# Moving the per-batch group-norm scalar chain from the Vector engine to the Scalar engine

A Trainium2 kernel in raw Bass, reviewed for correctness before it was run.

## The reference

~~~python
import numpy as np
import jax
import jax.numpy as jnp
def _softmax(x, axis=-1):
    return jax.nn.softmax(x, axis=axis)
def _gelu(x):
    return jax.nn.gelu(x, approximate=True)
def _silu(x):
    return jax.nn.silu(x)
def _sigmoid(x):
    return jax.nn.sigmoid(x)
def _layernorm(x, axis=-1, eps=1e-5):
    m = jnp.mean(x, axis=axis, keepdims=True)
    v = jnp.var(x, axis=axis, keepdims=True)
    return (x - m) / jnp.sqrt(v + eps)
def _scatter_add(tgt, idx, src, axis=0):
    return tgt.at[idx].add(src)
def _segment_sum(src, seg, n):
    return jax.ops.segment_sum(src, seg, n)
kernel_name = 'mk_conv_preact_d1_conv_nchw128_108dbe'
def setup_inputs(seed: int = 0):
    np.random.seed(seed)
    _w = jnp.asarray
    def _rec_inputs():
        import jax
        import jax.numpy as jnp
        _gk = jax.random.key(seed)
        x = -7.109e-05 + 0.9999 * jax.random.normal(jax.random.fold_in(_gk, 1), (8, 128, 256, 256), jnp.float32)
        return x
    x = _rec_inputs()
    def _L0_conv_setup():
        import jax, jax.numpy as jnp
        import numpy as np
        EPS = 1e-06
        key = jax.random.key(seed)
        kx, kw, kb = jax.random.split(key, 3)
        C = 128
        x = jax.random.normal(kx, (8, C, 256, 256), dtype=jnp.float32)
        W = jax.random.normal(kw, (C, C), dtype=jnp.float32) * (1.0 / np.sqrt(C))
        b = jax.random.normal(kb, (C,), dtype=jnp.float32) * 0.01
        return {'x': x, 'W': W, 'b': b}
    _L0_conv_all = _L0_conv_setup()
    _L0_conv_in = {k: v for k, v in _L0_conv_all.items() if k in ('W', 'b', )}
    del _L0_conv_all
    return {
        "x": x,
        "L0_conv_W": _L0_conv_in["W"],
        "L0_conv_b": _L0_conv_in["b"],
    }
def reference(x, L0_conv_W, L0_conv_b):
    import jax
    import jax.numpy as jnp
    def _L0_conv_ref(x, W, b):
        import jax, jax.numpy as jnp
        import numpy as np
        EPS = 1e-06
        u = jnp.mean(x, axis=1, keepdims=True)
        var = jnp.var(x, axis=1, keepdims=True, ddof=1)
        s = jnp.sqrt(var)
        n_x = (x - u) / (s + EPS)
        n_x = jnp.einsum('bchw,oc->bohw', n_x, W) + b[None, :, None, None]
        return x * n_x
    def _gn(v, G=32, eps=1e-5):
        B_, C_, H_, W_ = v.shape
        g = v.reshape(B_, G, C_ // G, H_, W_)
        m = jnp.mean(g, axis=(2, 3, 4), keepdims=True)
        s = jnp.var(g, axis=(2, 3, 4), keepdims=True)
        return ((g - m) / jnp.sqrt(s + eps)).reshape(v.shape)
    def _ln_c(v, eps=1e-6):
        m = jnp.mean(v, axis=1, keepdims=True)
        s = jnp.var(v, axis=1, keepdims=True)
        return (v - m) / jnp.sqrt(s + eps)
    def _ln_t(v, eps=1e-5):
        m = jnp.mean(v, axis=-1, keepdims=True)
        s = jnp.var(v, axis=-1, keepdims=True)
        return (v - m) / jnp.sqrt(s + eps)
    def _to_tokens(v):
        B_, C_, H_, W_ = v.shape
        return v.reshape(B_, C_, H_ * W_).transpose(0, 2, 1)
    def _from_tokens(t, like):
        B_, C_, H_, W_ = like.shape
        return t.transpose(0, 2, 1).reshape(B_, C_, H_, W_)
    x = x + _L0_conv_ref(_gn(x), L0_conv_W, L0_conv_b)
    return x
_drawn_inputs = setup_inputs
def setup_inputs(seed=0):
    import zlib
    import numpy as np
    out = dict(_drawn_inputs(seed))
    spreads = {}
    factors = {'L0_conv_b': 8.0}
    for name, (base, spread) in spreads.items():
        noise = np.random.default_rng([zlib.crc32(name.encode()), seed]).standard_normal(out[name].shape)
        drawn = base * np.exp(spread * noise) if base else spread * noise
        out[name] = jnp.asarray(drawn.astype(out[name].dtype))
    for name, factor in factors.items():
        out[name] = (out[name] * factor).astype(out[name].dtype)
    return out
~~~

## The kernel before

This version passed the check below.

~~~python
import numpy as np
import concourse.bass as bass
from concourse import mybir
from contextlib import ExitStack
F32 = mybir.dt.float32
BF16 = mybir.dt.bfloat16
ALU = mybir.AluOpType
ACT = mybir.ActivationFunctionType
AXIS_X = mybir.AxisListType.X
P = 128
GROUPS = 32
GN_EPS = 1e-5
NORM_EPS = 1e-6
TINY = 1e-30
SLOT = 1024
CHUNK = 128
TILES = 4
PARTS = SLOT // (TILES * CHUNK)
SPLIT = 4
ROWS = SPLIT * PARTS
BANK = 512
BUFFERS = 49
KEPT = 33
KEPT_FIRST = 8
KEPT_UNTIL = 42
PIVOT_STEP = 0
STATS_UNTIL = 58
STATS_DVE = 24
FIRST_DVE = 42
CHAIN_STEPS = 3
LAG_VAR = SPLIT
LAG_ROOT, LAG_FIT = LAG_VAR + 1, LAG_VAR + 2
LAG_SPREAD = LAG_VAR + CHAIN_STEPS
LAG_FACTOR = LAG_SPREAD + 1
LAG_OUT = LAG_SPREAD + 2
LAG_STORE = LAG_SPREAD + 3
NORM_LEAD = 1
LEAD = 3
STATS_LEAD = 2
STORE_STEPS = 1
DROP_STEPS = 2
LOAD_GAP = 0.62
CONST_COLS = {"group_avg": P, "sum_rows": ROWS * 32, "rows_bc": 1, "rows_c": 1, "norm_eps": 1}
def constants(channels):
    per = channels // GROUPS
    row = np.arange(P)
    piece = row % 32 // ROWS
    parts = {
        "group_avg": (row[:, None] // per == row[None] // per) / per,
        "sum_rows": np.tile(np.arange(32)[None] % ROWS == np.arange(ROWS)[:, None], (P, 1, 1)).reshape(P, -1),
        "rows_bc": ((piece == 1) | (piece == 2)).astype(np.float32)[:, None],
        "rows_c": (piece == 2).astype(np.float32)[:, None],
        "norm_eps": np.full((P, 1), NORM_EPS),
    }
    const = np.concatenate([parts[k].astype(np.float32) for k in CONST_COLS], axis=1)
    pick = np.zeros((P, ROWS, TILES), np.float32)
    for k in range(ROWS):
        for t in range(TILES):
            pick[(row // 32 == t) & (row % 32 % ROWS == k) & (piece < 3), k, t] = -0.5
    return const, pick.reshape(P, -1).astype(mybir.dt.np(BF16)), np.eye(P, dtype=np.float32)
def plan_statistics(slots, dve, until, free_phases):
    places = [t for t in range(until) if t % SPLIT in free_phases and t > PIVOT_STEP]
    begun = [(PIVOT_STEP, "dve", [PIVOT_STEP])]
    for d in range(dve - 1):
        step = places[d * len(places) // (dve - 1)]
        begun.append((step, "dve", [step]))
    passes = 2 * (slots - dve)
    at = [PIVOT_STEP + 1 + p * (until - PIVOT_STEP - 1) // passes for p in range(passes)]
    begun += [(at[p] + 0.5, "act", at[p:p + 2]) for p in range(0, passes, 2)]
    begun.sort()
    return Plan(begun)
class Places:
    def __init__(self, slots, kept, streamed, plan):
        self.slots = slots
        self.tenants = [[] for _ in range(BUFFERS)]
        drops = slots - len(kept)
        latest = {("stats", i): begin - STATS_LEAD for i, begin in enumerate(plan.begin)}
        latest.update({("stream", s): s - LEAD for s in streamed})
        begin = self.spaced(latest)
        span = {}
        for i in range(slots):
            if i < drops:
                span["stats", i] = begin["stats", i], plan.steps[i][-1] + DROP_STEPS
            else:
                span["stats", i] = begin["stats", i], slots + kept[i - drops] + LAG_STORE + STORE_STEPS
        for s in streamed:
            span["stream", s] = begin["stream", s], s + LAG_STORE + STORE_STEPS
        self.span = span
        self.buffer = {}
        for k in range(len(kept)):
            self.put(("stats", drops + k), k)
        for s in streamed:
            self.put(("stream", s), min(self.free("stream", s), key=lambda p: self.room(p, ("stream", s))[0]))
        for i in range(drops):
            self.put(("stats", i), max(self.free("stats", i), key=lambda p: min(self.room(p, ("stats", i)))))
        for p in range(BUFFERS):
            self.tenants[p].sort(key=lambda t: span[t][0] % slots)
    def spaced(self, latest):
        order = sorted(latest, key=lambda t: (latest[t], t))
        begin, after = dict(latest), latest[order[0]] + self.slots
        for _ in range(3):
            for tenant in reversed(order):
                begin[tenant] = after = min(latest[tenant], after - LOAD_GAP)
            after += self.slots
        return begin
    def put(self, tenant, p):
        self.buffer[tenant] = p
        self.tenants[p].append(tenant)
    def room(self, p, tenant):
        start, end = self.span[tenant]
        before, after = self.slots, self.slots
        for other in self.tenants[p]:
            o_start, o_end = self.span[other]
            gap = (o_start - start) % self.slots
            after = min(after, gap - (end - start))
            before = min(before, (self.slots - gap) % self.slots - (o_end - o_start))
        return before, after
    def free(self, kind, i):
        found = [p for p in range(BUFFERS) if min(self.room(p, (kind, i))) >= 0]
        assert found, (kind, i, self.span[kind, i])
        return found
    def turn(self, tenant, kind):
        same = sorted((t for t in self.tenants[self.buffer[tenant]] if t[0] == kind), key=lambda t: self.span[t][0])
        return same.index(tenant), len(same)
    def predecessors(self, tenant):
        mine = self.tenants[self.buffer[tenant]]
        at = mine.index(tenant)
        start = self.span[tenant][0]
        for k in range(1, len(mine) + 1):
            other = mine[at - k]
            o_start = self.span[other][0]
            yield other, -int((start - o_start) // self.slots) if other != tenant else 1
class Plan:
    def __init__(self, begun):
        self.engine = [engine for _, engine, _ in begun]
        self.begin = [steps[0] for _, _, steps in begun]
        self.steps = [steps for _, _, steps in begun]
        self.index = [self.engine[:i].count(e) for i, e in enumerate(self.engine)]
        self.bn_slots, self.act_slots = self.engine.count("dve"), self.engine.count("act")
    def at(self, step, engine):
        return [(i, p) for i, steps in enumerate(self.steps) if self.engine[i] == engine
                for p, t in enumerate(steps) if t == step]
def norm_gate_kernel(nc, x, w, bias, const, pick, ident, out):
    batches, _, pixels = x.shape
    slots = pixels // SLOT
    sets = slots // SPLIT
    others = KEPT - KEPT_FIRST
    kept_slots = list(range(KEPT_FIRST)) + [KEPT_FIRST + i * (KEPT_UNTIL - KEPT_FIRST) // others for i in range(others)]
    streamed_slots = [s for s in range(slots) if s not in kept_slots]
    drops = slots - KEPT
    assert slots * SLOT == pixels
    plan = plan_statistics(slots, STATS_DVE, STATS_UNTIL, range(3, SPLIT))
    first_plan = plan_statistics(slots, FIRST_DVE, STATS_UNTIL, range(SPLIT))
    assert len(plan.begin) == len(first_plan.begin) == slots
    places = Places(slots, kept_slots, streamed_slots, plan)
    def bn_before(n):
        return 0 if n == 0 else n * plan.bn_slots + (first_plan.bn_slots - plan.bn_slots)
    def act_before(n):
        if n == 0:
            return 0
        return n * (2 * plan.act_slots) + 2 * (first_plan.act_slots - plan.act_slots)
    with ExitStack() as ctx:
        def sb(name, shape, dt=F32):
            return ctx.enter_context(nc.sbuf_tensor(name, shape, dt))
        def ps(name, shape):
            return ctx.enter_context(nc.psum_tensor(name, shape, F32))
        def sem(name):
            return ctx.enter_context(nc.semaphore(name))
        tiles = sb("tiles", [P, BUFFERS, SLOT])
        squares = sb("squares", [P, 2, SLOT])
        scaled = sb("scaled", [P, 2, SLOT])
        unused = sb("unused", [P, 2, SLOT], mybir.dt.uint8)
        const_sb = sb("const_sb", [P, sum(CONST_COLS.values())])
        pick_sb = sb("pick_sb", [P, ROWS * TILES], BF16)
        w_t = sb("w_t", [P, P])
        bias_sb = sb("bias_sb", [P, 1])
        w_sum = sb("w_sum", [P, 1])
        bn = sb("bn", [P, 2 * plan.bn_slots, 6])
        act_sums = sb("act_sums", [P, 2, max(plan.act_slots, first_plan.act_slots)])
        gn = sb("gn", [P, 16])
        new_scalars = sb("new_scalars", [P, 4])
        norm_scalars = sb("norm_scalars", [P, 2])
        gate_shift = sb("gate_shift", [P, 1])
        out_shift = sb("out_shift", [P, 1])
        sum_sq = sb("sum_sq", [P, CHUNK])
        var = sb("var", [P, CHUNK])
        root = sb("root", [P, CHUNK])
        approx = sb("approx", [P, CHUNK])
        miss = sb("miss", [P, CHUNK])
        piece = sb("piece", [P, CHUNK], BF16)
        pieces = sb("pieces", [P, 2, CHUNK], BF16)
        factor = sum_sq
        sums_ps = ps("sums_ps", [P, 2, BANK // CHUNK, CHUNK])
        small_ps = sums_ps[:, 0, 0, 0:P]
        factor_ps = ps("factor_ps", [P, SLOT])
        proj_ps = ps("proj_ps", [P, 2, SLOT])
        at, col = {}, 0
        for name, n in CONST_COLS.items():
            at[name] = const_sb[:, col:col + n]
            col += n
        w_in = scaled[:, 0, 0:P]
        w_centred = scaled[:, 0, P:2 * P]
        ident_sb = scaled[:, 0, 2 * P:3 * P]
        bn_first = scaled[:, 1, 0:2 * first_plan.bn_slots * 6].rearrange("p (a b) -> p a b", b=6)
        neg_mean, inv_std, mean, gate_new = (new_scalars[:, i:i + 1] for i in range(4))
        consts_loaded = sem("consts_loaded")
        stats_loaded = [sem(f"stats_loaded{p}") for p in range(BUFFERS)]
        stream_loaded = {p: sem(f"stream_loaded{p}") for p in sorted({places.buffer["stream", s] for s in streamed_slots})}
        stored = [sem(f"stored{p}") for p in range(BUFFERS)]
        w_sum_ready = sem("w_sum_ready")
        w_centred_ready = sem("w_centred_ready")
        w_turned = sem("w_turned")
        w_ready = sem("w_ready")
        bn_done = sem("bn_done")
        act_done = sem("act_done")
        gn_step = sem("gn_step")
        group_mean_done = sem("group_mean_done")
        group_var_done = sem("group_var_done")
        gn_root_done = sem("gn_root_done")
        norm_scalars_set = sem("norm_scalars_set")
        gate_shift_set = sem("gate_shift_set")
        out_shift_set = sem("out_shift_set")
        normed = sem("normed")
        squared = sem("squared")
        summed = sem("summed")
        factors_spread = sem("factors_spread")
        scaled_done = sem("scaled_done")
        projected = sem("projected")
        gated = sem("gated")
        finished = sem("finished")
        sum_sq_done = sem("sum_sq_done")
        var_sum_done = sem("var_sum_done")
        var_done = sem("var_done")
        root_done = sem("root_done")
        root_sq_done = sem("root_sq_done")
        root_eps_done = sem("root_eps_done")
        approx_done = sem("approx_done")
        miss_done = sem("miss_done")
        miss_scaled = sem("miss_scaled")
        miss_squared = sem("miss_squared")
        factor_done = sem("factor_done")
        piece_a_done = sem("piece_a_done")
        rest_done = sem("rest_done")
        piece_b_done = sem("piece_b_done")
        pieces_done = sem("pieces_done")
        SUM_SQ_AFTER = 1
        GN_STEPS = 19
        GN_STEP = slots - 5
        def held_by(s):
            return places.buffer[("stats", drops + kept_slots.index(s)) if s in kept_slots else ("stream", s)]
        def place(s):
            return tiles[:, held_by(s), :]
        stores = [[s for s in range(slots) if held_by(s) == p] for p in range(BUFFERS)]
        def steps(own, before, nxt):
            return range(slots if own or nxt else LAG_STORE)
        def behind(step, lag, own, before, nxt=False):
            s = step - lag
            return s % slots if (before if s < 0 else own if s < slots else nxt) else None
        def set_behind(step, lag, b, own, before):
            if (step - lag) % SPLIT or behind(step, lag, own, before) is None:
                return None
            return b * sets + (step - lag) // SPLIT + 1
        def sums_of(s):
            return sums_ps[:, s // SPLIT % 2, 0:2, :]
        def var_ps(s):
            return sums_ps[:, s // SPLIT % 2, 2, :]
        def wait_stats_data(eng, n, i):
            p = places.buffer["stats", i]
            turn, uses = places.turn(("stats", i), "stats")
            eng.wait_ge(stats_loaded[p], (n * uses + turn + 1) * 16)
            return tiles[:, p, :]
        def bn_of(of):
            return bn_first if of is first_plan else bn
        def pivot_of(of):
            return bn_of(of)[:, 0, 1:2]
        def over_periods(period, looks_ahead=False):
            for b in range(-1, batches + 1):
                ahead = {"more": b + 2 < batches} if looks_ahead else {}
                period(b, own=0 <= b < batches, before=b > 0, nxt=b + 1 < batches, **ahead)
        def columns(s):
            return slice(s * SLOT, (s + 1) * SLOT)
        def at_batch(array, b, s):
            return array[b, :, columns(s)]
        block = ctx.enter_context(nc.Block())
        @block.sync
        def _(sp):
            sp.dma_start(const_sb[:, :], const).then_inc(consts_loaded, 16)
            sp.dma_start(pick_sb[:, :], pick).then_inc(consts_loaded, 16)
            sp.dma_start(w_in, w).then_inc(consts_loaded, 16)
            sp.dma_start(ident_sb, ident).then_inc(consts_loaded, 16)
            sp.dma_start(bias_sb[:, :], bias).then_inc(consts_loaded, 16)
            def wait_item_done(n, i):
                of = first_plan if n == 0 else plan
                if of.engine[i] == "dve":
                    sp.wait_ge(bn_done, bn_before(n) + (of.index[i] + 1))
                else:
                    sp.wait_ge(act_done, act_before(n) + 2 * (of.index[i] + 1))
            def wait_buffer_free(tenant, b):
                for (kind, i), back in places.predecessors(tenant):
                    if 0 <= b - back + (kind == "stats") < batches:
                        break
                else:
                    return
                if kind == "stats" and i < drops:
                    wait_item_done(b - back + 1, i)
                else:
                    p = places.buffer[kind, i]
                    s = i if kind == "stream" else kept_slots[i - drops]
                    n = b - back if kind == "stream" else b - back + 1
                    sp.wait_ge(stored[p], (n * len(stores[p]) + stores[p].index(s) + 1) * 16)
            def load(tenant, b):
                kind, i = tenant
                p = places.buffer[tenant]
                wait_buffer_free(tenant, b)
                if kind == "stream":
                    sp.dma_start(tiles[:, p, :], at_batch(x, b, i)).then_inc(stream_loaded[p], 16)
                else:
                    s = streamed_slots[i] if i < drops else kept_slots[i - drops]
                    sp.dma_start(tiles[:, p, :], at_batch(x, b + 1, s)).then_inc(stats_loaded[p], 16)
            order = sorted(places.span, key=lambda t: (places.span[t][0], t))
            def period(b, own, before, nxt, more):
                for tenant in order:
                    start = places.span[tenant][0]
                    if (nxt if tenant[0] == "stats" else own) and (start >= 0 or not own):
                        load(tenant, b)
                for tenant in order:
                    start = places.span[tenant][0]
                    if start < 0 and (more if tenant[0] == "stats" else nxt):
                        load(tenant, b + 1)
            over_periods(period, looks_ahead=True)
            for p in range(BUFFERS):
                sp.wait_ge(stored[p], batches * len(stores[p]) * 16)
        @block.gpsimd
        def _(pool):
            def norm(b, step, s, own):
                batch = b if step + NORM_LEAD < slots else b + 1
                if s == 0:
                    pool.wait_ge(gn_step, (batch + 1) * GN_STEPS)
                    if own:
                        pool.wait_ge(normed, batch * slots)
                    nc.gpsimd.tensor_copy(norm_scalars[:, :], new_scalars[:, 0:2]).then_inc(norm_scalars_set, 1)
                    pool.wait_ge(norm_scalars_set, batch + 1)
                if s in streamed_slots:
                    turn, uses = places.turn(("stream", s), "stream")
                    pool.wait_ge(stream_loaded[held_by(s)], (batch * uses + turn + 1) * 16)
                nc.gpsimd.tensor_scalar(place(s), place(s), norm_scalars[:, 0:1], norm_scalars[:, 1:2],
                                        ALU.add, ALU.mult).then_inc(normed, 1)
            def finish(b, step, s, before):
                if s == 0:
                    if before:
                        pool.wait_ge(finished, b * slots)
                    nc.gpsimd.tensor_copy(out_shift[:, :], mean).then_inc(out_shift_set, 1)
                    pool.wait_ge(out_shift_set, b + 1)
                pool.wait_ge(gated, b * slots + step - LAG_OUT + 1)
                nc.gpsimd.tensor_scalar(place(s), place(s), 1.0, out_shift[:, 0:1],
                                        ALU.mult, ALU.add).then_inc(finished, 1)
            def correct(done):
                pool.wait_ge(approx_done, done)
                pool.wait_ge(miss_done, done)
                nc.gpsimd.tensor_tensor(miss[:, :], miss[:, :], approx[:, :], ALU.mult).then_inc(miss_scaled, 1)
                pool.wait_ge(miss_scaled, done)
                nc.gpsimd.tensor_tensor(miss[:, :], miss[:, :], approx[:, :], ALU.mult).then_inc(miss_squared, 1)
            def split_first(done):
                pool.wait_ge(piece_a_done, done)
                nc.gpsimd.tensor_tensor(factor[:, :], factor[:, :], piece[:, :], ALU.subtract).then_inc(rest_done, 1)
            def split_second(done, step):
                pool.wait_ge(piece_b_done, done)
                nc.gpsimd.tensor_tensor(pieces[:, (step - LAG_FIT) // SPLIT % 2, :], factor[:, :], piece[:, :],
                                        ALU.subtract).then_inc(pieces_done, 1)
            def period(b, own, before, nxt):
                for step in steps(own, before, nxt):
                    root_of = set_behind(step, LAG_ROOT, b, own, before)
                    fit_of = set_behind(step, LAG_FIT, b, own, before)
                    if (s := behind(step, -NORM_LEAD, own, before, nxt)) is not None:
                        norm(b, step, s, own)
                    if fit_of is not None:
                        split_first(fit_of)
                    if root_of is not None:
                        pool.wait_ge(root_sq_done, root_of)
                        nc.gpsimd.tensor_tensor(miss[:, :], var[:, :], miss[:, :], ALU.subtract).then_inc(miss_done, 1)
                        correct(root_of)
                    if (s := behind(step, LAG_OUT, own, before)) is not None:
                        finish(b, step, s, before)
                    if fit_of is not None:
                        split_second(fit_of, step)
            over_periods(period)
        @block.scalar
        def _(act):
            act.wait_ge(consts_loaded, 80)
            def statistics(n, step, of, count):
                for i, which in todo[:count]:
                    data = wait_stats_data(act, n, i)
                    a = of.index[i]
                    if a == 0 and which == 0:
                        act.wait_ge(bn_done, bn_before(n) + 1)
                    done = 2 * a + which
                    if n > 0 or done >= 2:
                        act.wait_ge(act_done, act_before(n) + (done - 1))
                    nc.scalar.activation(unused[:, which, :], data, (ACT.Identity, ACT.Square)[which], bias=pivot_of(of),
                                         scale=-1.0, accum_out=act_sums[:, which, a:a + 1]).then_inc(act_done, 1)
                del todo[:count]
            todo = []
            def period(b, own, before, nxt):
                of = plan if own else first_plan
                for step in steps(own, before, nxt):
                    if nxt:
                        todo.extend(of.at(step, "act"))
                    if own:
                        act.wait_ge(normed, b * slots + step + 1)
                        if before or step >= 2:
                            act.wait_ge(summed, b * slots + step - 1)
                        nc.scalar.activation(squares[:, step % 2, :], place(step), ACT.Square).then_inc(squared, 1)
                    if (done := set_behind(step, LAG_ROOT, b, own, before)) is not None:
                        act.wait_ge(var_done, done)
                        nc.scalar.activation(root[:, :], var[:, :], ACT.Sqrt).then_inc(root_done, 1)
                        act.wait_ge(root_done, done)
                        nc.scalar.add(approx[:, :], root[:, :], at["norm_eps"]).then_inc(root_eps_done, 1)
                        nc.scalar.activation(miss[:, :], root[:, :], ACT.Square).then_inc(root_sq_done, 1)
                    if (done := set_behind(step, LAG_FIT, b, own, before)) is not None:
                        act.wait_ge(factor_done, done)
                        nc.scalar.activation(piece[:, :], factor[:, :], ACT.Identity, scale=at["rows_bc"]).then_inc(piece_a_done, 1)
                        statistics(b + 1, step, of, 1)
                        act.wait_ge(rest_done, done)
                        nc.scalar.activation(piece[:, :], factor[:, :], ACT.Identity, scale=at["rows_c"]).then_inc(piece_b_done, 1)
                    if (done := set_behind(step, LAG_VAR, b, own, before)) is not None:
                        statistics(b + 1, step, of, SUM_SQ_AFTER)
                        act.wait_ge(summed, b * slots + step)
                        nc.scalar.activation(sum_sq[:, :], sums_of(step - LAG_VAR)[:, 0, :], ACT.Square).then_inc(sum_sq_done, 1)
                    statistics(b + 1, step, of, len(todo))
                    if nxt and step == GN_STEP + 3:
                        act.wait_ge(gn_step, (b + 1) * GN_STEPS + 12)
                        nc.scalar.activation(gn[:, 9:10], gn[:, 8:9], ACT.Sqrt).then_inc(gn_root_done, 1)
                    if (s := behind(step, LAG_STORE, own, before)) is not None:
                        act.wait_ge(finished, b * slots + step - LAG_STORE + 1)
                        b_of = b if step >= LAG_STORE else b - 1
                        act.dma_start(at_batch(out, b_of, s), place(s)).then_inc(stored[held_by(s)], 16)
            over_periods(period)
        @block.vector
        def _(dve):
            dve.wait_ge(consts_loaded, 80)
            nc.vector.reduce_sum(w_sum[:, :], w_in, AXIS_X).then_inc(w_sum_ready, 1)
            dve.wait_ge(w_sum_ready, 1)
            nc.vector.tensor_scalar(w_sum[:, :], w_sum[:, :], 1.0 / P, None, ALU.mult).then_inc(w_sum_ready, 1)
            dve.wait_ge(w_sum_ready, 2)
            nc.vector.tensor_scalar(w_centred, w_in, w_sum[:, 0:1], None, ALU.subtract).then_inc(w_centred_ready, 1)
            dve.wait_ge(w_turned, 1)
            nc.vector.tensor_copy(w_t[:, :], small_ps[:, 0:P]).then_inc(w_ready, 1)
            def gn_scalars(n, part, of):
                done = [(0, 9, 11, 12)[part]]
                def then(instruction):
                    done[0] += 1
                    instruction.then_inc(gn_step, 1)
                    dve.wait_ge(gn_step, n * GN_STEPS + done[0])
                def cell(i, m=1):
                    return gn[:, i:i + m]
                if part == 0:
                    total = slots * SLOT
                    bn_part = of.bn_slots / slots
                    dve.wait_ge(bn_done, bn_before(n) + of.bn_slots)
                    then(nc.vector.bn_aggr(cell(0, 2), bn_of(of)[:, 0:2 * of.bn_slots, :].rearrange("p a b -> p (a b)")))
                    dve.wait_ge(act_done, act_before(n) + 2 * of.act_slots)
                    then(nc.vector.reduce_sum(cell(2, 2), act_sums[:, :, 0:of.act_slots], AXIS_X))
                    then(nc.vector.tensor_scalar(cell(2, 2), cell(2, 2), 1.0 / total, None, ALU.mult))
                    then(nc.vector.tensor_scalar(cell(4), cell(0), pivot_of(of), None, ALU.subtract))
                    then(nc.vector.tensor_scalar(cell(5), cell(4), cell(4), cell(1), ALU.mult, ALU.add))
                    then(nc.vector.tensor_scalar(cell(4), cell(4), bn_part, cell(2), ALU.mult, ALU.subtract))
                    then(nc.vector.tensor_scalar(cell(5), cell(5), bn_part, cell(3), ALU.mult, ALU.add))
                    then(nc.vector.tensor_scalar(cell(5), cell(4), cell(4), cell(5), ALU.mult, ALU.subtract))
                    then(nc.vector.tensor_scalar(cell(6), cell(4), pivot_of(of), None, ALU.add))
                elif part == 1:
                    dve.wait_ge(group_mean_done, n + 1)
                    then(nc.vector.tensor_scalar(cell(7), cell(6), small_ps[:, 0:1], None, ALU.subtract))
                    then(nc.vector.tensor_scalar(cell(7), cell(7), cell(7), cell(5), ALU.mult, ALU.subtract))
                elif part == 2:
                    dve.wait_ge(group_var_done, n + 1)
                    then(nc.vector.tensor_scalar(cell(8), small_ps[:, 1:2], 0.0, GN_EPS, ALU.max, ALU.add))
                else:
                    dve.wait_ge(gn_root_done, n + 1)
                    then(nc.vector.reciprocal(cell(10), cell(9)))
                    then(nc.vector.tensor_scalar(cell(11), cell(8), cell(10), cell(9), ALU.mult, ALU.add))
                    then(nc.vector.tensor_scalar(cell(11), cell(11), 0.5, None, ALU.mult))
                    if n > 0:
                        dve.wait_ge(out_shift_set, n)
                    then(nc.vector.tensor_scalar(neg_mean, small_ps[:, 0:1], -1.0, None, ALU.mult))
                    then(nc.vector.tensor_copy(mean, small_ps[:, 0:1]))
                    then(nc.vector.tensor_scalar(gate_new, cell(11), bias_sb[:, 0:1], None, ALU.add))
                    then(nc.vector.reciprocal(inv_std, cell(11)))
                    assert done[0] == GN_STEPS
            def period(b, own, before, nxt):
                of = plan if own else first_plan
                for step in steps(own, before, nxt):
                    def scale():
                        if (s := behind(step, LAG_FACTOR, own, before)) is None:
                            return
                        count = b * slots + step - LAG_FACTOR
                        dve.wait_ge(factors_spread, count + 1)
                        if before or s >= 2:
                            dve.wait_ge(projected, count - 1)
                        nc.vector.tensor_tensor(scaled[:, s % 2, :], place(s), factor_ps[:, :], ALU.mult)\
                            .then_inc(scaled_done, 1)
                    def gate():
                        if (s := behind(step, LAG_OUT, own, before)) is None:
                            return
                        if s == 0:
                            if before:
                                dve.wait_ge(gated, b * slots)
                            nc.vector.tensor_copy(gate_shift[:, :], gate_new).then_inc(gate_shift_set, 1)
                            dve.wait_ge(gate_shift_set, b + 1)
                        dve.wait_ge(projected, b * slots + step - LAG_OUT + 1)
                        nc.vector.scalar_tensor_tensor(out=place(s), in0=proj_ps[:, s % 2, :], scalar=gate_shift[:, 0:1],
                                                       in1=place(s), op0=ALU.add, op1=ALU.mult).then_inc(gated, 1)
                    def var_of_sums(ready):
                        dve.wait_ge(sum_sq_done, ready)
                        nc.vector.scalar_tensor_tensor(out=var_ps(step - LAG_VAR), in0=sum_sq[:, :], scalar=-1.0 / P,
                                                       in1=sums_of(step - LAG_VAR)[:, 1, :], op0=ALU.mult, op1=ALU.add)\
                            .then_inc(var_sum_done, 1)
                        dve.wait_ge(var_sum_done, ready)
                        nc.vector.tensor_scalar(var[:, :], var_ps(step - LAG_VAR), TINY, 1.0 / (P - 1), ALU.max, ALU.mult)\
                            .then_inc(var_done, 1)
                    scale()
                    if nxt and step == GN_STEP + 3:
                        gn_scalars(b + 1, 2, of)
                    if (ready := set_behind(step, LAG_ROOT, b, own, before)) is not None:
                        dve.wait_ge(root_eps_done, ready)
                        nc.vector.reciprocal(approx[:, :], approx[:, :]).then_inc(approx_done, 1)
                    if (ready := set_behind(step, LAG_FIT, b, own, before)) is not None:
                        dve.wait_ge(miss_squared, ready)
                        nc.vector.scalar_tensor_tensor(out=factor[:, :], in0=miss[:, :], scalar=-2.0, in1=approx[:, :],
                                                       op0=ALU.add, op1=ALU.mult).then_inc(factor_done, 1)
                    gate()
                    if (ready := set_behind(step, LAG_VAR, b, own, before)) is not None:
                        var_of_sums(ready)
                    if nxt:
                        for i, _ in of.at(step, "dve"):
                            data = wait_stats_data(dve, b + 1, i)
                            j = 2 * of.index[i]
                            nc.vector.bn_stats(bn_of(of)[:, j, :], data[:, 0:BANK])
                            nc.vector.bn_stats(bn_of(of)[:, j + 1, :], data[:, BANK:SLOT]).then_inc(bn_done, 1)
                    if nxt and step == GN_STEP:
                        gn_scalars(b + 1, 0, of)
                    if nxt and step == GN_STEP + 2:
                        gn_scalars(b + 1, 1, of)
                    if nxt and step == GN_STEP + 3:
                        gn_scalars(b + 1, 3, of)
            over_periods(period)
        @block.tensor
        def _(pe):
            pe.wait_ge(consts_loaded, 80)
            pe.wait_ge(w_centred_ready, 1)
            nc.tensor.matmul(small_ps[:, 0:P], w_centred, ident_sb, start=True, stop=True).then_inc(w_turned, 1)
            pe.wait_ge(w_ready, 1)
            def chunk(h, t):
                first = (h * TILES + t) * CHUNK
                return slice(first, first + CHUNK)
            def spread(b, step, s):
                if s % SPLIT == 0:
                    pe.wait_ge(pieces_done, b * sets + (step - LAG_SPREAD) // SPLIT + 1)
                if step != LAG_SPREAD or b > 0:
                    pe.wait_ge(scaled_done, b * slots + step - LAG_SPREAD)
                for h in range(PARTS):
                    for t in range(TILES):
                        j = (s % SPLIT * PARTS + h) * TILES + t
                        mm = nc.tensor.matmul(factor_ps[:, chunk(h, t)], pick_sb[:, j:j + 1].to_broadcast([P, P]),
                                              pieces[:, s // SPLIT % 2, :], start=True, stop=True)
                mm.then_inc(factors_spread, 1)
            def sums(b, s, before):
                pe.wait_ge(squared, b * slots + s + 1)
                if s % SPLIT == 0 and (before or s >= 2 * SPLIT):
                    pe.wait_ge(var_done, b * sets + s // SPLIT - 1)
                for which, data in enumerate((place(s), squares[:, s % 2, :])):
                    for h in range(PARTS):
                        k = s % SPLIT * PARTS + h
                        rows = at["sum_rows"][:, 32 * k:32 * k + 32]
                        for t in range(TILES):
                            mm = nc.tensor.matmul(sums_of(s)[32 * t:32 * t + 32, which, :], rows, data[:, chunk(h, t)],
                                                  start=(which == 0 and k == 0), stop=(which == 1 and k == ROWS - 1),
                                                  skip_group_check=True)
                mm.then_inc(summed, 1)
            def project(b, step, s):
                count = b * slots + step - LAG_FACTOR
                pe.wait_ge(scaled_done, count + 1)
                if step >= LAG_FACTOR + 2 or b > 0:
                    pe.wait_ge(gated, count - 1)
                for h in range(0, SLOT, BANK):
                    for q in range(0, P, 32):
                        mm = nc.tensor.matmul(proj_ps[q:q + 32, s % 2, h:h + BANK], w_t[:, q:q + 32],
                                              scaled[:, s % 2, h:h + BANK], start=True, stop=True)
                mm.then_inc(projected, 1)
            def period(b, own, before, nxt):
                for step in steps(own, before, nxt):
                    if nxt and step == GN_STEP + 2:
                        pe.wait_ge(gn_step, (b + 1) * GN_STEPS + 9)
                        if own:
                            pe.wait_ge(var_done, b * sets + (sets - 1))
                        nc.tensor.matmul(small_ps[:, 0:1], at["group_avg"], gn[:, 6:7], start=True, stop=True)\
                            .then_inc(group_mean_done, 1)
                    if nxt and step == GN_STEP + 3:
                        pe.wait_ge(gn_step, (b + 1) * GN_STEPS + 11)
                        nc.tensor.matmul(small_ps[:, 1:2], at["group_avg"], gn[:, 7:8], start=True, stop=True)\
                            .then_inc(group_var_done, 1)
                    if (s := behind(step, LAG_SPREAD, own, before)) is not None:
                        spread(b, step, s)
                    if (s := behind(step, LAG_FACTOR, own, before)) is not None:
                        project(b, step, s)
                    if own:
                        sums(b, step, before)
            over_periods(period)
def kernel(x, L0_conv_W, L0_conv_b):
    import concourse.bacc as bacc
    from concourse.bass_utils import run_bass_kernel_spmd
    batches, channels, height, width = x.shape
    const, pick, ident = constants(channels)
    arrays = {
        "x": np.ascontiguousarray(x).reshape(batches, channels, height * width),
        "w": np.ascontiguousarray(L0_conv_W),
        "bias": np.ascontiguousarray(L0_conv_b).reshape(channels, 1),
        "const": const,
        "pick": pick,
        "ident": ident,
    }
    nc = bacc.Bacc("TRN2", target_bir_lowering=False, num_devices=1, dynamic_dma_scratch_size=1024)
    args = [nc.dram_tensor(k, a.shape, mybir.dt.from_np(a.dtype), kind="ExternalInput").ap() for k, a in arrays.items()]
    out = nc.dram_tensor("out", arrays["x"].shape, F32, kind="ExternalOutput").ap()
    norm_gate_kernel(nc, *args, out)
    result = run_bass_kernel_spmd(nc, [arrays], core_ids=[0])
    return result.results[0]["out"].reshape(x.shape)
~~~

## The change

The group-norm scalars of the next batch (mean, deviation, gate shift) were computed by a long chain of tiny Vector instructions near the end of each batch. The change keeps `bn_aggr`, `reduce_sum` and two reciprocals on Vector and rewrites the rest as Scalar activations with per-partition scale and bias. The gather starts one step earlier, so moments, deviation and spread spread over steps 58 to 62. New semaphores hand values between Scalar, Vector and Pool.

~~~diff
--- before.py
+++ after.py
@@ -39,9 +39,9 @@
 STATS_LEAD = 2
 STORE_STEPS = 1
 DROP_STEPS = 2
 LOAD_GAP = 0.62
-CONST_COLS = {"group_avg": P, "sum_rows": ROWS * 32, "rows_bc": 1, "rows_c": 1, "norm_eps": 1}
+CONST_COLS = {"group_avg": P, "sum_rows": ROWS * 32, "rows_bc": 1, "rows_c": 1, "norm_eps": 1, "gn_eps": 1}
 def constants(channels):
     per = channels // GROUPS
     row = np.arange(P)
     piece = row % 32 // ROWS
@@ -50,8 +50,9 @@
         "sum_rows": np.tile(np.arange(32)[None] % ROWS == np.arange(ROWS)[:, None], (P, 1, 1)).reshape(P, -1),
         "rows_bc": ((piece == 1) | (piece == 2)).astype(np.float32)[:, None],
         "rows_c": (piece == 2).astype(np.float32)[:, None],
         "norm_eps": np.full((P, 1), NORM_EPS),
+        "gn_eps": np.full((P, 1), GN_EPS),
     }
     const = np.concatenate([parts[k].astype(np.float32) for k in CONST_COLS], axis=1)
     pick = np.zeros((P, ROWS, TILES), np.float32)
     for k in range(ROWS):
@@ -212,12 +213,14 @@
         w_turned = sem("w_turned")
         w_ready = sem("w_ready")
         bn_done = sem("bn_done")
         act_done = sem("act_done")
+        gn_gathered = sem("gn_gathered")
         gn_step = sem("gn_step")
+        gn_inverse_done = sem("gn_inverse_done")
+        inv_std_done = sem("inv_std_done")
         group_mean_done = sem("group_mean_done")
         group_var_done = sem("group_var_done")
-        gn_root_done = sem("gn_root_done")
         norm_scalars_set = sem("norm_scalars_set")
         gate_shift_set = sem("gate_shift_set")
         out_shift_set = sem("out_shift_set")
         normed = sem("normed")
@@ -243,10 +246,10 @@
         rest_done = sem("rest_done")
         piece_b_done = sem("piece_b_done")
         pieces_done = sem("pieces_done")
         SUM_SQ_AFTER = 1
-        GN_STEPS = 19
-        GN_STEP = slots - 5
+        GN_STEPS = 18
+        GN_STEP = slots - 6
         def held_by(s):
             return places.buffer[("stats", drops + kept_slots.index(s)) if s in kept_slots else ("stream", s)]
         def place(s):
             return tiles[:, held_by(s), :]
@@ -335,8 +338,9 @@
             def norm(b, step, s, own):
                 batch = b if step + NORM_LEAD < slots else b + 1
                 if s == 0:
                     pool.wait_ge(gn_step, (batch + 1) * GN_STEPS)
+                    pool.wait_ge(inv_std_done, batch + 1)
                     if own:
                         pool.wait_ge(normed, batch * slots)
                     nc.gpsimd.tensor_copy(norm_scalars[:, :], new_scalars[:, 0:2]).then_inc(norm_scalars_set, 1)
                     pool.wait_ge(norm_scalars_set, batch + 1)
@@ -398,8 +402,44 @@
                         act.wait_ge(act_done, act_before(n) + (done - 1))
                     nc.scalar.activation(unused[:, which, :], data, (ACT.Identity, ACT.Square)[which], bias=pivot_of(of),
                                          scale=-1.0, accum_out=act_sums[:, which, a:a + 1]).then_inc(act_done, 1)
                 del todo[:count]
+            def cell(i, m=1):
+                return gn[:, i:i + m]
+            def gn_then(instruction, n, done):
+                instruction.then_inc(gn_step, 1)
+                act.wait_ge(gn_step, n * GN_STEPS + done)
+            def moments(n, of):
+                total = slots * SLOT
+                bn_part = of.bn_slots / slots
+                act.wait_ge(gn_gathered, 2 * n + 2)
+                gn_then(nc.scalar.activation(cell(4), cell(0), ACT.Identity, bias=pivot_of(of), scale=-1.0), n, 1)
+                gn_then(nc.scalar.activation(cell(5), cell(4), ACT.Identity, bias=cell(1), scale=cell(4)), n, 2)
+                gn_then(nc.scalar.activation(cell(6, 2), cell(2, 2), ACT.Copy, scale=1.0 / total), n, 3)
+                gn_then(nc.scalar.activation(cell(8), cell(4), ACT.Identity, bias=cell(6), scale=bn_part), n, 4)
+                gn_then(nc.scalar.activation(cell(9), cell(5), ACT.Identity, bias=cell(7), scale=bn_part), n, 5)
+                gn_then(nc.scalar.activation(cell(10), cell(8), ACT.Copy, scale=-1.0), n, 6)
+                gn_then(nc.scalar.activation(cell(11), cell(8), ACT.Identity, bias=pivot_of(of), scale=-1.0), n, 7)
+                gn_then(nc.scalar.activation(cell(4), cell(8), ACT.Identity, bias=cell(9), scale=cell(10)), n, 8)
+            def deviation(n):
+                act.wait_ge(group_mean_done, n + 1)
+                gn_then(nc.scalar.activation(cell(5), small_ps[:, 0:1], ACT.Identity, bias=cell(11), scale=-1.0), n, 9)
+                gn_then(nc.scalar.activation(cell(12), cell(5), ACT.Identity, bias=cell(4), scale=cell(5)), n, 10)
+            def spread_of_group(n):
+                act.wait_ge(group_var_done, n + 1)
+                gn_then(nc.scalar.activation(cell(8), small_ps[:, 1:2], ACT.Relu), n, 11)
+                gn_then(nc.scalar.add(cell(9), cell(8), at["gn_eps"]), n, 12)
+                gn_then(nc.scalar.activation(cell(13), cell(9), ACT.Sqrt), n, 13)
+                gn_then(nc.scalar.activation(neg_mean, small_ps[:, 0:1], ACT.Copy, scale=-1.0), n, 14)
+                if n > 0:
+                    act.wait_ge(out_shift_set, n)
+                gn_then(nc.scalar.activation(mean, small_ps[:, 0:1], ACT.Copy), n, 15)
+                act.wait_ge(gn_inverse_done, n + 1)
+                gn_then(nc.scalar.activation(cell(10), cell(14), ACT.Identity, bias=cell(13), scale=cell(9)), n, 16)
+                gn_then(nc.scalar.activation(cell(15), cell(10), ACT.Copy, scale=0.5), n, 17)
+                if n > 0:
+                    act.wait_ge(gate_shift_set, n)
+                gn_then(nc.scalar.activation(gate_new, cell(15), ACT.Identity, bias=bias_sb[:, 0:1]), n, 18)
             todo = []
             def period(b, own, before, nxt):
                 of = plan if own else first_plan
                 for step in steps(own, before, nxt):
@@ -409,8 +449,10 @@
                         act.wait_ge(normed, b * slots + step + 1)
                         if before or step >= 2:
                             act.wait_ge(summed, b * slots + step - 1)
                         nc.scalar.activation(squares[:, step % 2, :], place(step), ACT.Square).then_inc(squared, 1)
+                    if nxt and step == GN_STEP + 4:
+                        spread_of_group(b + 1)
                     if (done := set_behind(step, LAG_ROOT, b, own, before)) is not None:
                         act.wait_ge(var_done, done)
                         nc.scalar.activation(root[:, :], var[:, :], ACT.Sqrt).then_inc(root_done, 1)
                         act.wait_ge(root_done, done)
@@ -426,11 +468,12 @@
                         statistics(b + 1, step, of, SUM_SQ_AFTER)
                         act.wait_ge(summed, b * slots + step)
                         nc.scalar.activation(sum_sq[:, :], sums_of(step - LAG_VAR)[:, 0, :], ACT.Square).then_inc(sum_sq_done, 1)
                     statistics(b + 1, step, of, len(todo))
+                    if nxt and step == GN_STEP + 1:
+                        moments(b + 1, of)
                     if nxt and step == GN_STEP + 3:
-                        act.wait_ge(gn_step, (b + 1) * GN_STEPS + 12)
-                        nc.scalar.activation(gn[:, 9:10], gn[:, 8:9], ACT.Sqrt).then_inc(gn_root_done, 1)
+                        deviation(b + 1)
                     if (s := behind(step, LAG_STORE, own, before)) is not None:
                         act.wait_ge(finished, b * slots + step - LAG_STORE + 1)
                         b_of = b if step >= LAG_STORE else b - 1
                         act.dma_start(at_batch(out, b_of, s), place(s)).then_inc(stored[held_by(s)], 16)
@@ -444,49 +487,20 @@
             dve.wait_ge(w_sum_ready, 2)
             nc.vector.tensor_scalar(w_centred, w_in, w_sum[:, 0:1], None, ALU.subtract).then_inc(w_centred_ready, 1)
             dve.wait_ge(w_turned, 1)
             nc.vector.tensor_copy(w_t[:, :], small_ps[:, 0:P]).then_inc(w_ready, 1)
-            def gn_scalars(n, part, of):
-                done = [(0, 9, 11, 12)[part]]
-                def then(instruction):
-                    done[0] += 1
-                    instruction.then_inc(gn_step, 1)
-                    dve.wait_ge(gn_step, n * GN_STEPS + done[0])
-                def cell(i, m=1):
-                    return gn[:, i:i + m]
-                if part == 0:
-                    total = slots * SLOT
-                    bn_part = of.bn_slots / slots
-                    dve.wait_ge(bn_done, bn_before(n) + of.bn_slots)
-                    then(nc.vector.bn_aggr(cell(0, 2), bn_of(of)[:, 0:2 * of.bn_slots, :].rearrange("p a b -> p (a b)")))
-                    dve.wait_ge(act_done, act_before(n) + 2 * of.act_slots)
-                    then(nc.vector.reduce_sum(cell(2, 2), act_sums[:, :, 0:of.act_slots], AXIS_X))
-                    then(nc.vector.tensor_scalar(cell(2, 2), cell(2, 2), 1.0 / total, None, ALU.mult))
-                    then(nc.vector.tensor_scalar(cell(4), cell(0), pivot_of(of), None, ALU.subtract))
-                    then(nc.vector.tensor_scalar(cell(5), cell(4), cell(4), cell(1), ALU.mult, ALU.add))
-                    then(nc.vector.tensor_scalar(cell(4), cell(4), bn_part, cell(2), ALU.mult, ALU.subtract))
-                    then(nc.vector.tensor_scalar(cell(5), cell(5), bn_part, cell(3), ALU.mult, ALU.add))
-                    then(nc.vector.tensor_scalar(cell(5), cell(4), cell(4), cell(5), ALU.mult, ALU.subtract))
-                    then(nc.vector.tensor_scalar(cell(6), cell(4), pivot_of(of), None, ALU.add))
-                elif part == 1:
-                    dve.wait_ge(group_mean_done, n + 1)
-                    then(nc.vector.tensor_scalar(cell(7), cell(6), small_ps[:, 0:1], None, ALU.subtract))
-                    then(nc.vector.tensor_scalar(cell(7), cell(7), cell(7), cell(5), ALU.mult, ALU.subtract))
-                elif part == 2:
-                    dve.wait_ge(group_var_done, n + 1)
-                    then(nc.vector.tensor_scalar(cell(8), small_ps[:, 1:2], 0.0, GN_EPS, ALU.max, ALU.add))
-                else:
-                    dve.wait_ge(gn_root_done, n + 1)
-                    then(nc.vector.reciprocal(cell(10), cell(9)))
-                    then(nc.vector.tensor_scalar(cell(11), cell(8), cell(10), cell(9), ALU.mult, ALU.add))
-                    then(nc.vector.tensor_scalar(cell(11), cell(11), 0.5, None, ALU.mult))
-                    if n > 0:
-                        dve.wait_ge(out_shift_set, n)
-                    then(nc.vector.tensor_scalar(neg_mean, small_ps[:, 0:1], -1.0, None, ALU.mult))
-                    then(nc.vector.tensor_copy(mean, small_ps[:, 0:1]))
-                    then(nc.vector.tensor_scalar(gate_new, cell(11), bias_sb[:, 0:1], None, ALU.add))
-                    then(nc.vector.reciprocal(inv_std, cell(11)))
-                    assert done[0] == GN_STEPS
+            def gather(n, of):
+                dve.wait_ge(bn_done, bn_before(n) + of.bn_slots)
+                nc.vector.bn_aggr(gn[:, 0:2], bn_of(of)[:, 0:2 * of.bn_slots, :].rearrange("p a b -> p (a b)"))\
+                    .then_inc(gn_gathered, 1)
+                dve.wait_ge(act_done, act_before(n) + 2 * of.act_slots)
+                nc.vector.reduce_sum(gn[:, 2:4], act_sums[:, :, 0:of.act_slots], AXIS_X).then_inc(gn_gathered, 1)
+            def invert_root(n):
+                dve.wait_ge(gn_step, n * GN_STEPS + 13)
+                nc.vector.reciprocal(gn[:, 14:15], gn[:, 13:14]).then_inc(gn_inverse_done, 1)
+            def invert_std(n):
+                dve.wait_ge(gn_step, n * GN_STEPS + 17)
+                nc.vector.reciprocal(inv_std, gn[:, 15:16]).then_inc(inv_std_done, 1)
             def period(b, own, before, nxt):
                 of = plan if own else first_plan
                 for step in steps(own, before, nxt):
                     def scale():
@@ -503,8 +517,9 @@
                             return
                         if s == 0:
                             if before:
                                 dve.wait_ge(gated, b * slots)
+                            dve.wait_ge(gn_step, (b + 1) * GN_STEPS)
                             nc.vector.tensor_copy(gate_shift[:, :], gate_new).then_inc(gate_shift_set, 1)
                             dve.wait_ge(gate_shift_set, b + 1)
                         dve.wait_ge(projected, b * slots + step - LAG_OUT + 1)
                         nc.vector.scalar_tensor_tensor(out=place(s), in0=proj_ps[:, s % 2, :], scalar=gate_shift[:, 0:1],
@@ -517,10 +532,10 @@
                         dve.wait_ge(var_sum_done, ready)
                         nc.vector.tensor_scalar(var[:, :], var_ps(step - LAG_VAR), TINY, 1.0 / (P - 1), ALU.max, ALU.mult)\
                             .then_inc(var_done, 1)
                     scale()
-                    if nxt and step == GN_STEP + 3:
-                        gn_scalars(b + 1, 2, of)
+                    if nxt and step == GN_STEP + 4:
+                        invert_root(b + 1)
                     if (ready := set_behind(step, LAG_ROOT, b, own, before)) is not None:
                         dve.wait_ge(root_eps_done, ready)
                         nc.vector.reciprocal(approx[:, :], approx[:, :]).then_inc(approx_done, 1)
                     if (ready := set_behind(step, LAG_FIT, b, own, before)) is not None:
@@ -536,13 +551,11 @@
                             j = 2 * of.index[i]
                             nc.vector.bn_stats(bn_of(of)[:, j, :], data[:, 0:BANK])
                             nc.vector.bn_stats(bn_of(of)[:, j + 1, :], data[:, BANK:SLOT]).then_inc(bn_done, 1)
                     if nxt and step == GN_STEP:
-                        gn_scalars(b + 1, 0, of)
-                    if nxt and step == GN_STEP + 2:
-                        gn_scalars(b + 1, 1, of)
-                    if nxt and step == GN_STEP + 3:
-                        gn_scalars(b + 1, 3, of)
+                        gather(b + 1, of)
+                    if nxt and step == GN_STEP + 4:
+                        invert_std(b + 1)
             over_periods(period)
         @block.tensor
         def _(pe):
             pe.wait_ge(consts_loaded, 80)
@@ -587,17 +600,17 @@
                                               scaled[:, s % 2, h:h + BANK], start=True, stop=True)
                 mm.then_inc(projected, 1)
             def period(b, own, before, nxt):
                 for step in steps(own, before, nxt):
-                    if nxt and step == GN_STEP + 2:
-                        pe.wait_ge(gn_step, (b + 1) * GN_STEPS + 9)
+                    if nxt and step == GN_STEP + 3:
+                        pe.wait_ge(gn_step, (b + 1) * GN_STEPS + 8)
                         if own:
                             pe.wait_ge(var_done, b * sets + (sets - 1))
-                        nc.tensor.matmul(small_ps[:, 0:1], at["group_avg"], gn[:, 6:7], start=True, stop=True)\
+                        nc.tensor.matmul(small_ps[:, 0:1], at["group_avg"], gn[:, 11:12], start=True, stop=True)\
                             .then_inc(group_mean_done, 1)
-                    if nxt and step == GN_STEP + 3:
-                        pe.wait_ge(gn_step, (b + 1) * GN_STEPS + 11)
-                        nc.tensor.matmul(small_ps[:, 1:2], at["group_avg"], gn[:, 7:8], start=True, stop=True)\
+                    if nxt and step == GN_STEP + 4:
+                        pe.wait_ge(gn_step, (b + 1) * GN_STEPS + 10)
+                        nc.tensor.matmul(small_ps[:, 1:2], at["group_avg"], gn[:, 12:13], start=True, stop=True)\
                             .then_inc(group_var_done, 1)
                     if (s := behind(step, LAG_SPREAD, own, before)) is not None:
                         spread(b, step, s)
                     if (s := behind(step, LAG_FACTOR, own, before)) is not None:
~~~

## The check

The check is the build for the chip, then a run in the instruction-level simulator with its race detector on. The run must end, and the outputs must be finite and agree with the reference within bounds. The ways it can end:

A. it passes
B. a data race: two accesses to the same memory (SBUF, PSUM or DRAM) that nothing orders, a PSUM bank conflict among them
C. a semaphore race: a wait that different increments can meet, or an increment or clear that is not ordered with a wait and can change what the wait sees
D. deadlock or hang: instructions wait on each other for ever, whether the build finds the cycle, the simulator stops, or the run times out
E. NaN or inf turns up in an output or on the way
F. wrong values: finite, but they differ from the reference by more than the check allows
G. a read of memory that was never written or still holds another tile's data, or an access out of bounds
H. the build refuses the kernel: no space, an operand or instruction that the hardware rules do not allow, or a check of the builder such as low-precision accumulation
I. the chip stops the program with an error

## The review, before the run

Sizes: `slots` is 64, `sets` 16 and `GN_STEP` 58. Vector gathers at step 58, Scalar runs `moments` at 59, and Tensor's mean matmul and `deviation` are at 61. The variance matmul, `spread_of_group` and both inversions are at 62. Pool needs the result at 63.

**Deadlock.** This is the first risk, because all queues are in order.
- `gather` waits for every statistics pass. The last Scalar pass is at 1 + 79·57//80 = 57, drained by `statistics(b + 1, step, of, len(todo))` at step 57. Nothing there needs Vector past step 57.
- At 61, Tensor's mean matmul precedes its other work. It needs `gn_step` +8 (Scalar, 59) and `var_done` 16b+15, which is set 14 (Vector, 60).
- At 62, Scalar's square needs `summed` 64b+61, which Tensor gives at step 60. `spread_of_group` then waits on a matmul at the head of Tensor's step 62, which needs only +10 from step 61.
- Scalar blocks on `gn_inverse_done`. Vector reaches `invert_root` right after `scale()`, which needs `factors_spread` from Tensor's step 61.
- Vector's FIT at 62 needs Pool's step 61. `invert_std` needs +17, which Scalar reaches before its own FIT wait. No cycle appears.
- `out_shift_set` and `gate_shift_set` reach n = b+1 at step 9 of period b, long before step 62.

**Counts.** `gn_step` gets 8 + 2 + 8 = 18 increments, matching `GN_STEPS = 18`. Only Scalar increments it, and it waits on itself each time. `gn_gathered` gets two per batch against `2 * n + 2`. The two inverse semaphores get one each against n+1. The new wait in `gate`, `(b + 1) * GN_STEPS`, is the full count for batch b.

**`new_scalars`.** It now has two writers.
- Pool's copy of columns 0:2 waits both `gn_step` (Scalar's `neg_mean`) and `inv_std_done` (Vector's `inv_std`).
- Overwriting `mean` waits `out_shift_set`, and overwriting `gate_new` waits `gate_shift_set`.
- `neg_mean` and `inv_std` are overwritten only after Scalar has seen later `normed` counts, which follow Pool's copy.

**`gn` cells.**
- Cells 0 to 3 are rewritten by Vector only after it waited for +17 of the previous batch.
- Cells 11 and 12, read by Tensor, are protected by `group_mean_done` and `group_var_done`.
- Cell 13 is protected by `gn_inverse_done`.
- Cell 15 has no direct wait back to Scalar. The order runs `inv_std_done`, Pool, `normed`, Scalar, so it holds.
- Every cell is written before it is read.

**`bn`, `bn_first`, `act_sums`.** Vector no longer waits directly for `bn_aggr`. Its later wait for +13 follows Scalar's wait on `gn_gathered`, so reuse of `bn` and of `scaled[:, 1]` is ordered. That also covers Scalar's pivot reads. Scalar's next writes to `act_sums` follow the same `gn_gathered` wait.

**PSUM.** `small_ps` is in bank 0, while set 15 accumulates in bank 1. The mean matmul waits for set 14's variance, and the second matmul waits for Scalar's first read through +10. The next bank 0 sums wait `squared`, hence `normed`, hence all 18 steps. The second `start=True` clears accumulation bits but not column 0's data, as the Trainium skill's page "PSUM — Partial Sum Buffer" says.

**Numerics.** Cell 4 is p − m. Cell 5 is its square plus the variance. Cell 8 is p − mean because `act_sums[:, 0]` holds sums of p − x. Cell 11 is −cell 8 + p, the mean. Cell 4 becomes −D² + E, the variance. Cell 12 adds the squared group deviation. Relu then epsilon keeps the root positive. (v/r + r)/2 is the same correction as before, and the gate is still deviation plus bias.

**Build.** Scale and bias as [P,1] operands are legal by the Trainium skill's "ScalarE: Activation LUTs". One constant column adds 4 bytes to about 226 KB of 229 KB per partition. Net two semaphores are added, keeping the total under about 200. No reference to `gn_root_done` remains.

The least trusted place is the three-way handoff at step 62, including the indirect protection of cell 15. It closes on the lines above.

Chances: A 88%, B 4%, C 1%, D 3%, E 0.5%, F 1.5%, G 0.5%, H 1.5%, I 0%.
Forecast: A

## The result

The version passed the check. It also gave the right result on a Trainium2 chip.

## An earlier try

An earlier version of this change deadlocked:

~~~text
DeadlockException: Deadlock detected!
simulate(): machine quiescent with 18 timeline(s) still parked — deadlock:
  core 0 I-11565: parked on SemWait { wait: SyncWait { sync_type: semaphore, id: 221, ant_name: Some("gn_step"), wait_mode: sem_ge_imm, wait_value: Some(31), wait_reg: None }, receive_overhead_ns: 7 }
  core 0 I-11567: parked on DeviceAcquire { device: Engine { engine: DVE, component: WAIT_STAGE }, role: OTHER, parts: DeviceParts { mask: 65535, mode: 0 } }
  core 0 I-11569: parked on DeviceAcquire { device: Engine { engine: DVE, component: WAIT_STAGE }, role: OTHER, parts: DeviceParts { mask: 65535, mode: 0 } }
  core 0 I-11571: parked on DeviceAcquire { device: Engine { engine: DVE, component: WAIT_STAGE }, role: OTHER, parts: DeviceParts { mask: 65535, mode: 0 } }
  core 0 I-11573: parked on DeviceAcquire { device: Engine { engine: DVE, component: WAIT_STAGE }, role: OTHER, parts: DeviceParts { mask: 65535, mode: 0 } }
  core 0 I-17437: parked on SemWait { wait: SyncWait { sync_type: semaphore, id: 251, ant_name: Some("pieces_done"), wait_mode: sem_ge_imm, wait_value: Some(15), wait_reg: None }, receive_overhead_ns: 12 }
[cut]
~~~

From that version to this one:

~~~diff
--- before.py
+++ after.py
@@ -450,6 +450,8 @@
                         if before or step >= 2:
                             act.wait_ge(summed, b * slots + step - 1)
                         nc.scalar.activation(squares[:, step % 2, :], place(step), ACT.Square).then_inc(squared, 1)
+                    if nxt and step == GN_STEP + 4:
+                        spread_of_group(b + 1)
                     if (done := set_behind(step, LAG_ROOT, b, own, before)) is not None:
                         act.wait_ge(var_done, done)
                         nc.scalar.activation(root[:, :], var[:, :], ACT.Sqrt).then_inc(root_done, 1)
@@ -471,8 +473,6 @@
                         moments(b + 1, of)
                     if nxt and step == GN_STEP + 3:
                         deviation(b + 1)
-                    if nxt and step == GN_STEP + 4:
-                        spread_of_group(b + 1)
                     if (s := behind(step, LAG_STORE, own, before)) is not None:
                         act.wait_ge(finished, b * slots + step - LAG_STORE + 1)
                         b_of = b if step >= LAG_STORE else b - 1
~~~

## Why

**Step 62 is the riskiest place, and the earlier try decides it.** At that step the new chain crosses Tensor, Scalar, Vector, Scalar and Vector again, on queues that run in order. With `slots` = 64, `GN_STEP + 4` is 62. Since 62 − `LAG_FIT` = 56 is a multiple of four, the fit of set 14 also falls on this step.

Code order in the earlier try:
- Scalar at step 62 first reached the fit's `act.wait_ge(factor_done, done)`, and only near the end of the step, before the store, `spread_of_group(b + 1)`.
- Vector at step 62 first ran `scale()`, then `invert_root(b + 1)`, and only then the fit that ends in `.then_inc(factor_done, 1)`.

Vector therefore waited for `gn_step` from a call that stood behind Scalar's wait, and Scalar waited for `factor_done` from an instruction that stood behind Vector's wait.

The message fits. The parked wait on `gn_step` for 31 is 1·18 + 13, which is `invert_root(1)` in period 0. The wait on `pieces_done` for 15 is Tensor's `spread` at step 63, since (63 − 7)//4 + 1 = 15. Scalar's own wait is not in the printed part; it is inferred from the code. Period −1 passes this place because `behind` returns None for its fit, so nothing there waits for `factor_done`.

In the final version `spread_of_group` stands right after Scalar's square, before the fit:
- Scalar gives counts 11 to 15.
- `invert_root` gets its 13 and releases `gn_inverse_done`, and Scalar gives 16 to 18.
- Vector reaches its fit, and Scalar's wait on `factor_done` is then met.
- `invert_std` waits for 17, which now precedes Scalar's fit wait.

**The first links do not close another cycle.** Tensor's variance matmul waits for `(b + 1) * GN_STEPS + 10`, which `deviation` gives at step 61. The squares that Tensor needs at step 62 come before `spread_of_group` in Scalar's code.

**Same-engine reads.** Thirteen of the chain's eighteen activations read a `gn` cell that Scalar wrote earlier in the chain. `gn_then` increments `gn_step` and waits for the new count each time. Without that wait the next instruction could read an old cell (not run).

**Two writers of `new_scalars`.** Pool copies `neg_mean` and `inv_std` only after `pool.wait_ge(gn_step, (batch + 1) * GN_STEPS)` and `pool.wait_ge(inv_std_done, batch + 1)`. Dropping the second would leave Vector's write unordered with the copy (not run). Overwriting `gate_new` waits for `gate_shift_set`, because its reader is now on another engine than its writer.

**`small_ps`.** It shares bank 0 with the even sets. The mean matmul waits for `b * sets + (sets - 1)`, the variance of set 14. The next sums in that bank need `squared` of step 0, which Scalar issues after all 18 counts.

**Numbers.** Cells 8 and 11 carry p − mean and the mean, with p the pivot, and the new signs agree with Scalar's sums of p − x.

The evidence does not separate these guards: no run drops any single one. It does not show whether the change saves time.

## On a chip

The version also gave the right result on a Trainium2 chip, so little stays open for these inputs. How often the chip was run is not shown, and the indirect orderings, such as the one that protects cell 15, rest on the code and on the simulator's race detector, which reported nothing.

## The review in hindsight

The forecast A was right. The deciding step was to place the waits of step 62 in code order on both engines: "Vector reaches `invert_root` right after `scale()`" and "`invert_std` needs +17, which Scalar reaches before its own FIT wait." The earlier try differs in this point alone, with Scalar's fit wait ahead of `spread_of_group`, and it deadlocked. The "three-way handoff at step 62" was also the right place to trust least.

One loose point is the semaphore budget. The review says "keeping the total under about 200", and that holds for the kernel's own semaphores, which number at most 168. The message of the earlier try, however, gives `pieces_done`, the last one declared, the id 251. The Trainium skill's main page states 256 per core, so if ids run to 255 and the lower ones are not free, only a few are left. The build passed, so the conclusion stands, but the headroom may be smaller than the sentence suggests.

The deadlock argument also named the fit wait only in passing. The line that makes the order matter is `act.wait_ge(factor_done, done)`, whose producer stands behind `invert_root` on Vector.

## What to carry to other kernels

When a chain of scalar work moves to another engine, list for each step the waits and increments of both engines in code order, and check that no wait stands ahead of an increment that the other engine needs in order to release it. Moving one call from near the end of a step to a place before another wait was the whole difference between a deadlock and a pass here. Count the trips on which periodic work coincides with the chain: the prologue has no fit at that step and passes the place that parks in period 0.
